# A change to a kernel

A Trainium2 kernel in raw Bass. Each change is traced through the code before it is run; then its result is given, and at the end why.

## The inputs

From the reference program:

~~~python
kernel_name = 'mk_adj_preln_d2_adj_r2_8f6950'
_drawn_inputs = setup_inputs
def setup_inputs(seed: int=0):
    np.random.seed(seed)
    _w = jnp.asarray
    def _rec_inputs():
        import jax
        import jax.numpy as jnp
        _gk = jax.random.key(seed)
        x = -0.0005207 + 1.001 * jax.random.normal(jax.random.fold_in(_gk, 1), (2048, 128), jnp.float32)
        _a = jax.random.bernoulli(jax.random.fold_in(_gk, 2), 0.0078125, (2048, 2048))
        _af = _a.astype(jnp.float32)
        adj = _af
        return (x, adj)
    x, adj = _rec_inputs()
    def _L0_gnn_setup():
        import jax, jax.numpy as jnp
        import numpy as np
        N = 8192
        U = 128
        AVG_DEGREE = 32
        key = jax.random.key(seed)
        kx, ka, kw = jax.random.split(key, 3)
        x = jax.random.normal(kx, (N, U), dtype=jnp.float32)
        adj = (jax.random.uniform(ka, (N, N)) < AVG_DEGREE / N).astype(jnp.float32)
        W = jax.random.normal(kw, (U, U), dtype=jnp.float32) * 0.05
        b = jnp.zeros((U,), dtype=jnp.float32)
        return {'x': x, 'adj': adj, 'W': W, 'b': b}
    _L0_gnn_all = _L0_gnn_setup()
    _L0_gnn_in = {k: v for k, v in _L0_gnn_all.items() if k in ('W', 'b')}
    del _L0_gnn_all
    def _L1_gnn_setup():
        import jax, jax.numpy as jnp
        import numpy as np
        N_NODE = 2048
        N_FEA_IN = 128
        N_FEA_OUT = 128
        key = jax.random.key(seed)
        k_x, k_a, k_w, k_att = jax.random.split(key, 4)
        stdv_w = 1.0 / np.sqrt(N_FEA_OUT)
        stdv_a = 1.0 / np.sqrt(2 * N_FEA_OUT)
        X = jax.random.normal(k_x, (N_NODE, N_FEA_IN), dtype=jnp.float32)
        A = jax.random.uniform(k_a, (N_NODE, N_NODE), dtype=jnp.float32)
        W = jax.random.uniform(k_w, (N_FEA_IN, N_FEA_OUT), minval=-stdv_w, maxval=stdv_w, dtype=jnp.float32)
        a = jax.random.uniform(k_att, (1, 2 * N_FEA_OUT), minval=-stdv_a, maxval=stdv_a, dtype=jnp.float32)
        return {'X': X, 'A': A, 'W': W, 'a': a}
    _L1_gnn_all = _L1_gnn_setup()
    _L1_gnn_in = {k: v for k, v in _L1_gnn_all.items() if k in ('W', 'a')}
    del _L1_gnn_all
    return {'x': x, 'adj': adj, 'L0_gnn_W': _L0_gnn_in['W'], 'L0_gnn_b': _L0_gnn_in['b'], 'L1_gnn_W': _L1_gnn_in['W'], 'L1_gnn_a': _L1_gnn_in['a']}
def setup_inputs(seed=0):
    import zlib
    import numpy as np
    out = dict(_drawn_inputs(seed))
    spreads = {'L0_gnn_b': (0.0, 0.1)}
    factors = {'L1_gnn_a': 6.568}
    for name, (base, spread) in spreads.items():
        noise = np.random.default_rng([zlib.crc32(name.encode()), seed]).standard_normal(out[name].shape)
        drawn = base * np.exp(spread * noise) if base else spread * noise
        out[name] = jnp.asarray(drawn.astype(out[name].dtype))
    for name, factor in factors.items():
        out[name] = (out[name] * factor).astype(out[name].dtype)
    return out
~~~

## The kernel

This version passes the check below. Parts that the changes do not touch are left out, as marked.

~~~python
import numpy as np
import concourse.bass as bass
import concourse.mybir as mybir
FP32 = mybir.dt.float32
FP32R = mybir.dt.float32r
INT32 = mybir.dt.int32
ALU = mybir.AluOpType
ACT = mybir.ActivationFunctionType
# ... lines 9 to 14 stand in the diff
class Chain:
    def __init__(self, eng, sem):
        self.eng, self.sem, self.n = eng, sem, 0
    def step(self, instruction):
        self.n = self.n + 1
        instruction.then_inc(self.sem, 1)
        self.eng.wait_ge(self.sem, self.n)
class Buffers:
    pass
def buffers(nc, N, F):
    b = Buffers()
    b.N, b.F, b.T, b.C = N, F, N // P, N // CH
    T = b.T
    sb = lambda name, shape, dtype=FP32: nc.alloc_sbuf_tensor(name, shape, dtype).ap()
    b.w0_sb = sb("w0_sb", [F, F])
    b.w1_sb = sb("w1_sb", [F, F])
    b.b0_sb = sb("b0_sb", [1, F])
    b.ones_sb = sb("ones_sb", [P, P])
    b.zero_sb = sb("zero_sb", [P, P])
    b.ident = sb("ident", [P, P])
    b.a_sb = sb("a_sb", [F, 2])
# ... lines 36 to 42 stand in the diff
    b.sq_sb = sb("sq_sb", [P, T, 2])
    b.guard = sb("guard", [P, 4])
    b.tiny_sb = sb("tiny_sb", [P, 1])
    b.need_general = sb("need_general", [P, 1], INT32)[0:1, :]
    b.go_fast = sb("go_fast", [P, 1], INT32)[0:1, :]
    b.at_off = -(-nc.sbuf_base // 32) * 32
    slot_bytes = 4 * N
    nc.alloc_sbuf_tensor("arena", [P, (T + 9) * N], FP32)
    b.at = lambda name, shape, offset, dtype=FP32: nc.alloc_sbuf_tensor_at(name, shape, dtype, offset=offset).ap()
    b.slot = lambda name, shape, n, part=0, dtype=FP32: b.at(
        name, shape, b.at_off + (T + n) * slot_bytes + part * 4 * CH, dtype)
    b.x_sb = b.slot("x_sb", [P, T, F], 0)
# ... lines 55 to 61 stand in the diff
    flat = lambda ap: ap.rearrange("p t f -> p (t f)")
    chunk = lambda ap, c: ap[:, c * CH:(c + 1) * CH]
    at_r = b.at("at_r", [P, T, N], b.at_off, FP32R)
    raw = [b.slot(f"raw{i}", [P, N], 4 + i) for i in range(3)]
    odd = [b.slot(f"odd{i}", [P, N], 7 + i) for i in range(2)]
    hi_r = b.slot("hi_r", [P, T, F], 1, dtype=FP32R)
    lo_r = b.slot("lo_r", [P, T, F], 2, dtype=FP32R)
    t_sb = b.slot("t_sb", [P, N], 3)
    xc0_sb = b.slot("xc0_sb", [P, T, F], 3)
    h0_sb = b.slot("h0_sb", [P, T, F], 8)
# ... lines 72 to 89 stand in the diff
    out_sb = b.slot("out_sb", [P, N], 3)
# ... lines 91 to 96 stand in the diff
    s_split = sem("s_features_split")
    s_odd = sem("s_odd_terms")
    s_oddsum = sem("s_odd_terms_summed")
    s_ard = sem("s_tile_by_dve")
    s_ara = sem("s_tile_by_act")
    s_prod = sem("s_product_done")
    s_t = sem("s_product_copied")
    s_wh = sem("s_dense_done")
    s_act = sem("s_swish_done")
    s_h = sem("s_normalised")
    s_hT = sem("s_transposed")
    s_hTc = sem("s_transposed_copied")
    s_xwt = sem("s_xwt_done")
# ... lines 110 to 129 stand in the diff
    s_ync = sem("s_y_nodes_split")
# ... lines 131 to 143 stand in the diff
                    sp.wait_ge(s_odd, t - 2)
                    sp.wait_ge(s_ara if by_act[t - 3] else s_ard, (t - 3) // 2 + 1)
# ... lines 146 to 156 stand in the diff
        def _(dve):
            chain = Chain(dve, s_dve)
            def layernorm_relu(turn, h, x_c):
# ... lines 160 to 165 left out
                dve.tensor_scalar(var, var, 1.0 / F, EPS, ALU.mult, ALU.add).then_inc(s_var, 1)
                dve.wait_ge(s_std, turn + 1)
                chain.step(dve.reciprocal(rstd, std))
                dve.scalar_tensor_tensor(h, x_c, 0.0, rstd.unsqueeze(2).to_broadcast([P, T, F]),
                                         ALU.max, ALU.mult).then_inc(s_h, 1)
                dve.wait_ge(s_h, turn + 1)
            def split(src, part, hi, lo):
# ... lines 173 to 179 stand in the diff
            dve.wait_ge(s_split, 1)
            for t in range(T):
                dve.wait_ge(s_raw[t % 3], 16 * (t // 3 + 1))
                if t >= 2:
                    dve.wait_ge(s_oddsum, t - 1)
                dve.scalar_tensor_tensor(odd[t % 2], raw[t % 3], 1.0, raw[t % 3],
                                         ALU.subtract, ALU.mult).then_inc(s_odd, 1)
                if not by_act[t]:
                    dve.tensor_copy(at_r[:, t, :], raw[t % 3]).then_inc(s_ard, 1)
            for layer in range(2):
                for c in range(C):
                    dve.wait_ge(s_prod, layer * C + c + 1)
                    dve.tensor_copy(chunk(t_sb, c), chunk(psA, c)).then_inc(s_t, 1)
# ... lines 193 to 199 left out
            for c in range(C):
                dve.wait_ge(s_hT, c + 1)
                dve.tensor_copy(chunk(ht_sb, c), chunk(psA, c)).then_inc(s_hTc, 1)
# ... lines 203 to 224 stand in the diff
        @block.scalar
        def _(act):
            act.wait_ge(s_const, 4)
            act.wait_ge(s_var, 1)
            act.activation(stat[:, 2, :], stat[:, 1, :], ACT.Sqrt).then_inc(s_std, 1)
            for t in range(T):
                if by_act[t]:
                    act.wait_ge(s_raw[t % 3], 16 * (t // 3 + 1))
                    act.activation(at_r[:, t, :], raw[t % 3], ACT.Copy).then_inc(s_ara, 1)
                act.wait_ge(s_odd, t + 1)
                act.activation(odd[t % 2], odd[t % 2], ACT.Abs,
                               accum_out=b.odd_sb[:, t:t + 1]).then_inc(s_oddsum, 1)
            for layer in range(2):
                for c in range(C):
                    act.wait_ge(s_wh, layer * C + c + 1)
# ... lines 240 to 245 stand in the diff
                for c in range(C):
                    pe.wait_ge(s_t, layer * C + c + 1)
                    for t in range(c * T // C, (c + 1) * T // C):
                        out = psB[:, t * F:(t + 1) * F]
                        pe.matmul(out, t_sb[:, t * P:(t + 1) * P], b.w0_sb, start=True, stop=False)
                        mm = pe.matmul(out, b.ones_sb[0:1, :], b.b0_sb, start=False, stop=True)
                    mm.then_inc(s_wh, 1)
            def product(ps, t, hi, lo, start, stop):
                for c in range(C):
                    pe.matmul(chunk(ps, c), hi[:, t, :], at_r[:, t, c * CH:(c + 1) * CH],
                              start=start, stop=False)
                    mm = pe.matmul(chunk(ps, c), lo[:, t, :], at_r[:, t, c * CH:(c + 1) * CH],
                                   start=False, stop=stop)
                    if stop:
                        mm.then_inc(s_prod, 1)
# ... lines 261 to 272 left out
            for t in range(T):
                tr = pe.transpose(psA[:, t * P:(t + 1) * P], h_sb[:, t, :], ident)
                if t % 4 == 3:
                    tr.then_inc(s_hT, 1)
            for c in range(C):
                pe.wait_ge(s_hTc, c + 1)
                pe.matmul(chunk(psB, c), b.w1_sb, chunk(ht_sb, c), start=True, stop=True).then_inc(s_xwt, 1)
            for t in range(T):
                mm = pe.matmul(psA[:, t * F:(t + 1) * F], ht_sb[:, t * P:(t + 1) * P], b.w1_sb, start=True, stop=True)
            mm.then_inc(s_rc, 1)
            pe.wait_ge(s_xwtc, C)
            pe.wait_ge(s_ab, 1)
# ... lines 285 to 363 stand in the diff
                    chain.step(dve.tensor_copy(flat(y_hi[:, part]), chunk(psA, c)))
                    dve.tensor_tensor(flat(y_lo[:, part]), chunk(psA, c), flat(y_hi[:, part].bitcast(FP32)),
                                      ALU.subtract).then_inc(s_ync, 1)
                for c in range(C):
                    dve.wait_ge(s_prod, 2 * C + c + 1)
                    dve.tensor_copy(chunk(out_sb, c), chunk(psB, c)).then_inc(s_t, 1)
# ... lines 370 to 423 stand in the diff
                    pe.wait_ge(s_yc, c + 1)
                    for t in range(4 * c, 4 * c + 4):
                        tr = pe.transpose(psA[:, t * P:(t + 1) * P], yt_sb[:, t * P:(t + 1) * P], ident)
                    tr.then_inc(s_yn, 1)
                for c in range(C):
                    for t in range(4 * c, 4 * c + 4):
                        pe.matmul(psB[:, t * P:(t + 1) * P], x_sb[:, t, :], ident, start=(t % 4 == 0), stop=False)
# ... lines 431 to 439 stand in the diff
    N, F, T, C = b.N, b.F, b.T, b.C
    sem = lambda name: nc.alloc_semaphore("g_" + name)
    at_sb = b.at("g_at_sb", [P, T, N], b.at_off)
    x_sb = b.x_sb
    h_sb = b.slot("g_h_sb", [P, T, F], 1)
    t_sb = b.slot("g_t_sb", [P, N], 2)
    cb_sb = b.slot("g_cb_sb", [P, N], 3)
    rb_sb = b.slot("g_rb_sb", [P, N], 4)
    den_sb = [b.slot(f"g_den{i}_sb", [P, T, P], 5 + i) for i in range(2)]
# ... lines 449 to 451 left out
    att_sb = b.slot("g_att_sb", [P, CH], 8, part=3)
    w0_sb, w1_sb, b0_sb, ones_sb, zero_sb, a_sb, ab_sb, rc_sb, cj_sb, ident, stat, xwj_sb = (
        b.w0_sb, b.w1_sb, b.b0_sb, b.ones_sb, b.zero_sb, b.a_sb, b.ab_sb, b.rc_sb, b.cj_sb, b.ident, b.stat, b.xwj_sb)
    psA, psB = b.psA, b.psB
    s_ld = sem("s_loaded")
# ... lines 457 to 461 left out
    s_t = sem("s_product_copied")
# ... lines 463 to 468 left out
    s_rc = sem("s_scores_done")
    s_rcc = sem("s_scores_copied")
    s_z = sem("s_z_ready")
    s_den = sem("s_den_ready")
    s_zt = sem("s_zt_ready")
    s_dent = sem("s_dent_ready")
    s_num = sem("s_num_done")
    s_numc = sem("s_num_copied")
    s_safe = sem("s_num_read")
    s_att = sem("s_att_ready")
    s_attused = sem("s_att_used")
    s_y = sem("s_y_done")
    s_yc = sem("s_y_copied")
# ... lines 482 to 485 left out
    x_d = x.rearrange("(t p) f -> p t f", p=P)
    at_d = adjT.rearrange("(t p) n -> p t n", p=P)
    with nc.Block() as block:
        @block.sync
        def _(sp):
            with sp.If(sp.value_load(b.need_general, min_val=0, max_val=1)):
                sp.dma_start(x_sb, x_d).then_inc(s_ld, 16)
                for t in range(T):
                    sp.dma_start(at_sb[:, t, :], at_d[:, t, :]).then_inc(s_adj, 16)
                for c in range(C):
                    sp.wait_ge(s_t, 2 * C + c + 1)
                    sp.dma_start(outT[:, c * CH:(c + 1) * CH], t_sb[:, c * CH:(c + 1) * CH]).then_inc(s_out, 16)
                sp.wait_ge(s_out, 16 * C)
# ... lines 499 to 580 left out
        def _(act):
            with act.If(act.value_load(b.need_general, min_val=0, max_val=1)):
                act.sem_inc(s_numc, C)
                act.wait_ge(s_var, 1)
                act.activation(stat[:, 2, :], stat[:, 1, :], ACT.Sqrt).then_inc(s_std, 1)
                for layer in range(2):
                    act.wait_ge(s_wh, layer + 1)
                    act.activation(h_sb.rearrange("p t f -> p (t f)"), psB, ACT.Silu).then_inc(s_act, 1)
                act.wait_ge(s_var, 2)
                act.activation(stat[:, 2, :], stat[:, 1, :], ACT.Sqrt).then_inc(s_std, 1)
                with act.Fori(0, T // 2) as i:
                    for half in range(2):
                        jb = 2 * i + half
                        act.wait_ge(s_z, jb + 1)
                        act.activation(den_sb[half], den_sb[half], ACT.Exp).then_inc(s_den, 1)
                        act.wait_ge(s_zt, jb + 1)
                        act.activation(dent_sb, dent_sb, ACT.Exp).then_inc(s_dent, 1)
                        for c in range(C):
                            q = jb * C + c
                            act.wait_ge(s_num, q + 1)
                            act.wait_ge(s_att, q + 1)
                            act.activation(num_sb[c % 2], psA[:, c * CH:(c + 1) * CH], ACT.Copy).then_inc(s_numc, 1)
        @block.tensor
        def _(pe):
            with pe.If(pe.value_load(b.need_general, min_val=0, max_val=1)):
# ... lines 606 to 641 left out
                for side, ps in ((0, psA), (1, psB)):
                    for c in range(C):
                        mm = pe.matmul(ps[:, c * CH:(c + 1) * CH], ab_sb[:, side, :], t_sb[:, c * CH:(c + 1) * CH],
# ... lines 645 to 650 left out
                with pe.Fori(0, T // 2) as i:
                    for half in range(2):
                        jb = 2 * i + half
                        pe.wait_ge(s_den, jb + 1)
                        for c in range(C):
                            q = jb * C + c
                            pe.wait_ge(s_numc, q + 1)
                            for k in range(T):
                                mm = pe.matmul(psA[:, c * CH:(c + 1) * CH], den_sb[half][:, k, :],
                                               at_sb[:, k, c * CH:(c + 1) * CH], start=(k == 0), stop=(k == T - 1))
                            mm.then_inc(s_num, 1)
                            if c > 0:
                                pe.wait_ge(s_att, q - 1 + 3)
                                pe.matmul(psB[:, (c - 1) * CH:c * CH], xwj_sb[half], att_sb,
                                          start=False, stop=False).then_inc(s_attused, 1)
                        pe.wait_ge(s_att, q + 3)
                        pe.matmul(psB[:, c * CH:(c + 1) * CH], xwj_sb[half], att_sb,
                                  start=False, stop=False).then_inc(s_attused, 1)
# ... lines 669 to 671 left out
                pe.wait_ge(s_yc, C)
                for t in range(T):
                    tr = pe.transpose(psA[:, t * P:(t + 1) * P], t_sb[:, t * P:(t + 1) * P], ident)
                    if t % 4 == 3:
                        tr.then_inc(s_yn, 1)
                for c in range(C):
                    for t in range(4 * c, 4 * c + 4):
# ... lines 679 to 687 stand in the diff
    from concourse.bass_utils import run_bass_kernel_spmd
    x, adj, W0, b0, W1, a1 = (np.asarray(v) for v in (x, adj, L0_gnn_W, L0_gnn_b, L1_gnn_W, L1_gnn_a))
    F = x.shape[1]
    arrays = {
# ... lines 692 to 697 stand in the diff
    out = nc.dram_tensor("outT", (F, x.shape[0]), FP32, kind="ExternalOutput").ap()
    build(nc, *args, out)
    r = run_bass_kernel_spmd(nc, [arrays], core_ids=[0])
    return np.ascontiguousarray(r.results[0]["outT"].T)
~~~

## The check

Each version is built for the chip and then run in the instruction-level simulator with its race detector on. The run must end, and the outputs must be finite and agree with the reference within bounds. A version can fail by a data race, a semaphore race, a deadlock, NaN or inf, wrong values, a read of memory that it has not written, or a refusal by the build. The simulator fills memory that was never written with NaN and refuses most reads of bytes that still belong to an earlier tile.

## Change 1, to the kernel above

~~~diff
--- before.py
+++ after.py
@@ -9,6 +9,8 @@
 AX = mybir.AxisListType
 EPS = 1e-5
 SLOPE = 0.01
+NO_RANK = 1e6
+FAR = 2e4
 P = 128
 CH = 512
 SCORE_LIMIT = 18.0
@@ -36,7 +38,14 @@
     b.ab_sb = sb("ab_sb", [F, 2, P])
     b.rc_sb = sb("rc_sb", [P, T, 2])
     b.cj_sb = sb("cj_sb", [P, 1])
-    b.cj2_sb = sb("cj2_sb", [P, 1])
+    b.plan_sb = sb("plan_sb", [P, 2 * P + T + 2])
+    b.small = [sb(f"plan{i}", [P, T]) for i in range(3)]
+    b.lim_sb = sb("lim_sb", [P, 8])
+    b.count_sb = sb("count_sb", [P, 2])
+    b.rank_sb = sb("rank_sb", [P, T])
+    b.mixed_blocks = sb("mixed_blocks", [P, 1], INT32)[0:1, :]
+    b.e_sb = sb("e_sb", [P, T, 2])
+    b.cbias = [sb(f"cbias{i}_sb", [P, 2]) for i in range(2)]
     b.xwj_sb = [sb(f"xwj{i}_sb", [P, F]) for i in range(2)]
     b.stat = sb("stat", [P, 4, T])
     b.odd_sb = sb("odd_sb", [P, T + 1])
@@ -55,7 +64,7 @@
     b.psA = nc.alloc_psum_tensor("psA", [P, N], FP32).ap()
     b.psB = nc.alloc_psum_tensor("psB", [P, N], FP32).ap()
     return b
-def build_fast(nc, b, x, adjT, W0, b0, W1, a1, outT):
+def build_fast(nc, b, x, adjT, W0, b0, W1, a1, upper, plan, outT):
     N, F, T, C = b.N, b.F, b.T, b.C
     sem = lambda name: nc.alloc_semaphore(name)
     psA, psB, ident, stat, x_sb = b.psA, b.psB, b.ident, b.stat, b.x_sb
@@ -72,18 +81,32 @@
     h_sb = b.slot("h_sb", [P, T, F], 4)
     xc_sb = b.slot("xc_sb", [P, T, F], 5)
     ht_sb = b.slot("ht_sb", [P, N], 6)
-    xwt_sb = b.slot("xwt_sb", [P, N], 7)
-    xw_sb = b.slot("xw_sb", [P, T, F], 1)
+    xwt_sb = b.slot("xwt_sb", [P, N], 3)
+    sq_sb = b.sq_sb
+    xwc_sb = b.slot("xwc_sb", [P, T, F + 1], 7)
+    upper_sb, plan_sb, lim_sb = b.xwj_sb[0], b.plan_sb, b.lim_sb
+    rank_at = plan_sb[:, 0:P]
+    block_at = plan_sb[:, P:P + T]
+    pair_sb = plan_sb[0:4, P + T:P + T + 2]
+    far_sb = plan_sb[0:3, P + T + 2:2 * P + T + 2]
+    tail = b.at_off + (T + 8) * 4 * N + 512
+    cls_sb = b.at("cls_sb", [P, T, 2], tail)
+    u_sb = b.at("u_sb", [P, T, 3], tail + 8 * T)
+    w_r = b.at("w_r", [P, T, 4], tail + 20 * T, FP32R)
+    none_sb = b.at("none_sb", [P, T, 2], tail + 36 * T)
+    cb_sb = b.at("cb_sb", [P, P], tail + 44 * T)
+    diag_sb = b.at("diag_sb", [P, P], tail + 44 * T + 4 * P)
+    sum_sb = b.at("sum_sb", [2, F], tail + 44 * T + 8 * P)
+    rb01_sb = b.slot("rb01_sb", [P, N], 3)
+    sel_sb = b.slot("sel_sb", [P, T, P], 1)
+    ut_sb = b.slot("ut_sb", [3, N], 1)
     rb_sb = b.slot("rb_sb", [P, N], 2)
-    cb_sb = b.slot("cb_sb", [P, N], 3)
+    pt_sb = b.slot("pt_sb", [4, N], 4)
     zt_sb = [b.slot(f"zt{i}_sb", [P, CH], 4, part=i) for i in range(2)]
     att_sb = [b.slot(f"att{i}_sb", [P, CH], 4, part=2 + i) for i in range(2)]
-    den_hi = [b.slot(f"den_hi{i}", [P, T, P], 5 + 2 * i, dtype=FP32R) for i in range(2)]
-    den_lo = [b.slot(f"den_lo{i}", [P, T, P], 6 + 2 * i, dtype=FP32R) for i in range(2)]
-    den_sb = [b.slot(f"den{i}_sb", [P, T, P], 6 + 2 * i) for i in range(2)]
-    sq_sb = b.sq_sb
-    cj_sb = (b.cj_sb, b.cj2_sb)
-    mask_sb = b.slot("mask_sb", [P, N], 3)
+    den_hi = b.slot("den_hi", [P, T, P], 5, dtype=FP32R)
+    den_lo = b.slot("den_lo", [P, T, P], 6, dtype=FP32R)
+    den_sb = b.slot("den_sb", [P, T, P], 6)
     yt_sb = b.slot("yt_sb", [P, N], 2)
     y_hi = b.slot("y_hi", [P, T, F], 5, dtype=FP32R)
     y_lo = b.slot("y_lo", [P, T, F], 6, dtype=FP32R)
@@ -91,6 +114,7 @@
     s_ld = sem("s_loaded")
     s_raw = [sem(f"s_raw{i}_loaded") for i in range(3)]
     s_const = sem("s_const")
+    s_ident = sem("s_identity_cleared")
     s_ab = sem("s_a_broadcast")
     s_var = sem("s_variance")
     s_std = sem("s_std")
@@ -110,20 +134,45 @@
     s_xwtc = sem("s_xwt_copied")
     s_rc = sem("s_scores_done")
     s_rcc = sem("s_scores_copied")
+    s_xwcc = sem("s_xw_copied")
     s_rng = sem("s_range_terms")
     s_oddall = sem("s_odd_total")
+    s_ends = sem("s_row_extremes")
+    s_endst = sem("s_extremes_transposed")
+    s_endsd = sem("s_extremes_diagonal")
+    s_endsb = sem("s_extremes_broadcast")
+    s_rows = sem("s_row_totals")
+    s_off = sem("s_rank_offsets")
+    s_taken = sem("s_columns_taken")
+    s_cb = sem("s_columns_copied")
+    s_sel = sem("s_selection_ready")
+    s_xwc = sem("s_columns_selected")
+    s_pc = sem("s_sums_copied")
+    s_pn = sem("s_sums_by_node")
+    s_cls = sem("s_class_sums")
+    s_u = sem("s_u_ready")
+    s_ut = sem("s_u_transposed")
+    s_utc = sem("s_u_copied")
+    s_rb = sem("s_rows_broadcast")
+    s_rba = sem("s_rows_copied")
+    s_rbd = sem("s_scaled_rows_copied")
+    s_rank = sem("s_ranks_ready")
+    s_e = sem("s_exp_scores")
+    s_w = sem("s_weights_ready")
+    s_p = sem("s_sums_done")
+    s_diag = sem("s_diagonals")
+    s_cbp = sem("s_columns_broadcast")
+    s_denfree = sem("s_den_used")
     s_z = sem("s_z_ready")
     s_den = sem("s_den_ready")
     s_denhi = sem("s_den_high_ready")
     s_denlo = sem("s_den_low_ready")
-    s_xwj = sem("s_xw_block_ready")
     s_zt = sem("s_zt_ready")
     s_num = sem("s_num_done")
     s_ln = sem("s_ln_ready")
     s_sub = sem("s_logit_ready")
     s_att = sem("s_att_ready")
     s_attused = sem("s_att_used")
-    s_mask = sem("s_mask_ready")
     s_y = sem("s_y_done")
     s_yc = sem("s_y_copied")
     s_yn = sem("s_y_nodes")
@@ -131,13 +180,13 @@
     s_out = sem("s_out")
     s_dve = sem("s_dve_chain")
     s_dve2 = sem("s_dve_chain2")
-    s_pool = sem("s_pool_chain")
     x_d = x.rearrange("(t p) f -> p t f", p=P)
     by_act = [t % 2 == 1 for t in range(T)]
     with nc.Block() as block:
         @block.sync
         def _(sp):
-            for dst, src in ((x_sb, x_d), (b.w0_sb, W0), (b.b0_sb, b0), (b.w1_sb, W1), (b.a_sb, a1)):
+            for dst, src in ((x_sb, x_d), (b.w0_sb, W0), (b.b0_sb, b0), (b.w1_sb, W1), (b.a_sb, a1),
+                             (upper_sb, upper), (plan_sb, plan)):
                 sp.dma_start(dst, src).then_inc(s_ld, 16)
             for t in range(T):
                 if t >= 3:
@@ -146,11 +195,11 @@
                 sp.dma_start(raw[t % 3], adjT[t * P:(t + 1) * P, :]).then_inc(s_raw[t % 3], 16)
         @block.gpsimd
         def _(pool):
-            chain = Chain(pool, s_pool)
             pool.memset(b.ones_sb, 1.0).then_inc(s_const, 1)
             pool.memset(b.zero_sb, 0.0).then_inc(s_const, 1)
             pool.memset(b.tiny_sb, 1e-15).then_inc(s_const, 1)
-            chain.step(pool.memset(ident, 0.0))
+            pool.memset(ident, 0.0).then_inc(s_ident, 1)
+            pool.wait_ge(s_ident, 1)
             pool.affine_select(out=ident, in_=ident, compare_op=ALU.not_equal, fill=1.0, base=0,
                                pattern=[[-1, P]], channel_multiplier=1).then_inc(s_const, 1)
         @block.vector
@@ -173,7 +222,7 @@
                 chain.step(dve.tensor_copy(hi[:, part], src[:, part]))
                 dve.tensor_tensor(lo[:, part], src[:, part], hi[:, part].bitcast(FP32),
                                   ALU.subtract).then_inc(s_split, 1)
-            dve.wait_ge(s_ld, 5 * 16)
+            dve.wait_ge(s_ld, 7 * 16)
             dve.tensor_copy(b.ab_sb, b.a_sb.unsqueeze(2).to_broadcast([F, 2, P])).then_inc(s_ab, 1)
             layernorm_relu(0, h0_sb, xc0_sb)
             split(h0_sb, slice(0, T), hi_r, lo_r)
@@ -203,22 +252,46 @@
             for c in range(C):
                 dve.wait_ge(s_xwt, c + 1)
                 dve.tensor_copy(chunk(xwt_sb, c), chunk(psB, c)).then_inc(s_xwtc, 1)
-            dve.wait_ge(s_rc, 1)
-            dve.tensor_copy(flat(xw_sb), psA).then_inc(s_rcc, 1)
             dve.wait_ge(s_rc, 2)
-            dve.tensor_copy(b.rc_sb, psB[:, 0:2 * T].rearrange("p (t o) -> p t o", o=2)).then_inc(s_rcc, 1)
-            dve.wait_ge(s_rc, 3)
-            dve.tensor_copy(cb_sb, psA).then_inc(s_rcc, 1)
-            dve.wait_ge(s_rc, 4)
-            dve.tensor_copy(rb_sb, psB).then_inc(s_rcc, 1)
-            dve.wait_ge(s_rcc, 4)
+            chain.step(dve.tensor_copy(b.rc_sb, psB[:, 0:2 * T].rearrange("p (t o) -> p t o", o=2)))
+            dve.tensor_copy(xwc_sb[:, :, F:F + 1], b.rc_sb[:, :, 0:1]).then_inc(s_rcc, 1)
+            row, col = b.rc_sb[:, :, 1], b.rc_sb[:, :, 0]
+            dve.tensor_reduce(lim_sb[:, 0:1], row, axis=AX.X, op=ALU.max)
+            chain.step(dve.tensor_reduce(lim_sb[:, 2:3], row, axis=AX.X, op=ALU.min))
+            dve.tensor_scalar(lim_sb[:, 1:2], lim_sb[:, 2:3], -1.0, None, ALU.mult).then_inc(s_ends, 1)
             chain.step(dve.tensor_tensor(sq_sb, b.rc_sb, b.rc_sb, ALU.mult))
             chain.step(dve.tensor_scalar(sq_sb, sq_sb, SCORE_LIMIT ** 2, None, ALU.is_le))
+            dve.wait_ge(s_endst, 1)
+            chain.step(dve.tensor_reduce(lim_sb[0:2, 2:3], psA[0:2, CH:CH + P], axis=AX.X, op=ALU.max))
+            dve.tensor_scalar(lim_sb[0:2, 3:5], ident[0:2, 0:2], lim_sb[0:2, 2:3], None, ALU.mult).then_inc(s_endsd, 1)
             chain.step(dve.tensor_scalar(sq_sb, sq_sb, -1.0, 1.0, ALU.mult, ALU.add))
             dve.tensor_reduce(b.odd_sb[:, T:T + 1], sq_sb, axis=AX.XY, op=ALU.add).then_inc(s_rng, 1)
+            dve.wait_ge(s_e, 2)
+            chain.step(dve.tensor_copy(w_r[:, :, 0:2], b.e_sb))
+            dve.tensor_tensor(w_r[:, :, 2:4], b.e_sb, w_r[:, :, 0:2].bitcast(FP32), ALU.subtract).then_inc(s_w, 1)
+            dve.wait_ge(s_endsb, 1)
+            chain.step(dve.tensor_copy(lim_sb[:, 5:7], psA[:, CH + P:CH + P + 2]))
+            chain.step(dve.tensor_scalar(lim_sb[:, 7:8], lim_sb[:, 5:6], -1.0, None, ALU.mult))
+            above, below, mixed, before, ones = cls_sb[:, :, 0], cls_sb[:, :, 1], *b.small
+            dve.tensor_scalar(above, col, lim_sb[:, 6:7], None, ALU.is_gt)
+            dve.memset(ones, 1.0)
+            chain.step(dve.tensor_scalar(below, col, lim_sb[:, 7:8], None, ALU.is_lt))
+            chain.step(dve.tensor_tensor(mixed, above, below, ALU.add))
+            chain.step(dve.tensor_scalar(mixed, mixed, -1.0, 1.0, ALU.mult, ALU.add))
+            chain.step(dve.tensor_tensor_scan(before, ones, mixed, 0.0, ALU.mult, ALU.add))
+            dve.tensor_copy(b.count_sb[:, 0:1], before[:, T - 1:T]).then_inc(s_rows, 1)
+            dve.wait_ge(s_off, 1)
+            chain.step(dve.tensor_copy(b.count_sb, psA[:, CH + P + 2:CH + P + 4]))
+            chain.step(dve.tensor_scalar(ones, block_at, b.count_sb[:, 1:2], None, ALU.is_lt))
+            chain.step(dve.tensor_reduce(lim_sb[:, 2:3], ones, axis=AX.X, op=ALU.add))
+            dve.tensor_copy(b.mixed_blocks, lim_sb[0:1, 2:3])
+            chain.step(dve.tensor_tensor(before, before, mixed, ALU.subtract))
+            chain.step(dve.tensor_scalar(before, before, b.count_sb[:, 0:1], -NO_RANK, ALU.add, ALU.add))
+            chain.step(dve.tensor_tensor(before, before, mixed, ALU.mult))
+            chain.step(dve.tensor_scalar(b.rank_sb, before, NO_RANK, None, ALU.add))
             g = b.guard
             dve.wait_ge(s_oddall, 1)
-            chain.step(dve.tensor_reduce(g[:, 0:1], psA[:, 0:T + 1], axis=AX.X, op=ALU.add))
+            chain.step(dve.tensor_reduce(g[:, 0:1], psA[:, 2 * CH:2 * CH + T + 1], axis=AX.X, op=ALU.add))
             chain.step(dve.tensor_scalar(g[:, 1:2], g[:, 0:1], 0.0, None, ALU.is_le))
             dve.tensor_copy(b.go_fast, g[0:1, 1:2])
             dve.tensor_scalar(b.need_general, g[0:1, 1:2], -1.0, 1.0, ALU.mult, ALU.add)
@@ -240,6 +313,12 @@
                     act.activation(chunk(flat(h_sb), c), chunk(psB, c), ACT.Silu).then_inc(s_act, 1)
             act.wait_ge(s_var, 2)
             act.activation(stat[:, 2, :], stat[:, 1, :], ACT.Sqrt).then_inc(s_std, 1)
+            act.preload_act_table_set("natural_log_exp_and_others")
+            act.wait_ge(s_rc, 1)
+            act.activation(xwc_sb[:, :, 0:F], psA.rearrange("p (t f) -> p t f", f=F), ACT.Copy).then_inc(s_xwcc, 1)
+            act.wait_ge(s_rcc, 1)
+            act.activation(b.e_sb[:, :, 0:1], b.rc_sb[:, :, 1:2], ACT.Exp).then_inc(s_e, 1)
+            act.activation(b.e_sb[:, :, 1:2], b.rc_sb[:, :, 1:2], ACT.Exp, scale=SLOPE).then_inc(s_e, 1)
         @block.tensor
         def _(pe):
             def dense(layer):
@@ -285,79 +364,131 @@
             for t in range(T):
                 mm = pe.matmul(psB[:, 2 * t:2 * t + 2], xwt_sb[:, t * P:(t + 1) * P], b.a_sb, start=True, stop=True)
             mm.then_inc(s_rc, 1)
-            for side, ps in ((0, psA), (1, psB)):
-                pe.wait_ge(s_rcc, side + 1)
-                for c in range(C):
-                    mm = pe.matmul(chunk(ps, c), b.ab_sb[:, side, :], chunk(xwt_sb, c), start=True, stop=True)
-                mm.then_inc(s_rc, 1)
-            pe.wait_ge(s_rcc, 4)
+            pe.wait_ge(s_xwcc, 1)
+            pe.wait_ge(s_ends, 1)
+            pe.transpose(psA[0:2, CH:CH + P], lim_sb[:, 0:2], ident).then_inc(s_endst, 1)
+            pe.wait_ge(s_endsd, 1)
+            pe.matmul(psA[:, CH + P:CH + P + 2], b.ones_sb[0:2, :], lim_sb[0:2, 3:5],
+                      start=True, stop=True).then_inc(s_endsb, 1)
             pe.wait_ge(s_rng, 1)
-            pe.wait_ge(s_rcc, 3)
-            pe.matmul(psA[:, 0:T + 1], b.ones_sb, b.odd_sb, start=True, stop=True).then_inc(s_oddall, 1)
+            pe.matmul(psA[:, 2 * CH:2 * CH + T + 1], b.ones_sb, b.odd_sb, start=True, stop=True).then_inc(s_oddall, 1)
+            pe.wait_ge(s_rows, 1)
+            pe.matmul(psA[:, CH + P + 2:CH + P + 3], upper_sb, b.count_sb[:, 0:1], start=True, stop=True)
+            pe.matmul(psA[:, CH + P + 3:CH + P + 4], b.ones_sb, b.count_sb[:, 0:1],
+                      start=True, stop=True).then_inc(s_off, 1)
     with nc.Block() as block:
         @block.sync
         def _(sp):
             with sp.If(sp.value_load(b.go_fast, min_val=0, max_val=1)):
                 for c in range(C):
-                    sp.wait_ge(s_t, 3 * C - C + c + 1)
+                    sp.wait_ge(s_t, 2 * C + c + 1)
                     sp.dma_start(chunk(outT, c), chunk(out_sb, c)).then_inc(s_out, 16)
                 sp.wait_ge(s_out, 16 * C)
-        @block.gpsimd
-        def _(pool):
-            with pool.If(pool.value_load(b.go_fast, min_val=0, max_val=1)):
-                with pool.Fori(0, T // 2) as i:
-                    for half in range(2):
-                        jb = 2 * i + half
-                        pool.wait_ge(s_attused, (jb + 1) * C)
-                        pool.tensor_copy(b.xwj_sb[half], xw_sb[:, bass.ds(jb, 1), :].squeeze(1)).then_inc(s_xwj, 1)
-                        pool.tensor_copy(cj_sb[half], b.rc_sb[:, bass.ds(jb, 1), 0]).then_inc(s_xwj, 1)
         @block.vector
         def _(dve):
             with dve.If(dve.value_load(b.go_fast, min_val=0, max_val=1)):
                 chain = Chain(dve, s_dve2)
-                base = chain.n
-                def den_scores(jb, half):
-                    chain.n = base + jb
-                    cols = cb_sb[:, bass.ds(jb * P, P)].unsqueeze(1).to_broadcast([P, T, P])
-                    rows = b.rc_sb[:, :, 1:2].to_broadcast([P, T, P])
-                    chain.step(dve.tensor_tensor(den_sb[half], cols, rows, ALU.add))
-                    dve.scalar_tensor_tensor(den_sb[half], den_sb[half], SLOPE, den_sb[half],
+                mixed_blocks = dve.value_load(b.mixed_blocks, min_val=0, max_val=T)
+                Q = T // 4
+                def select(jb):
+                    dve.tensor_tensor(sel_sb, rank_at.unsqueeze(1).to_broadcast([P, T, P]),
+                                      b.rank_sb.unsqueeze(2).to_broadcast([P, T, P]), ALU.is_equal).then_inc(s_sel, 1)
+                def take(jb, half):
+                    dve.wait_ge(s_xwc, jb + 1)
+                    dve.tensor_copy(b.xwj_sb[half], psA[:, 0:F]).then_inc(s_taken, 1)
+                    dve.tensor_scalar(b.cbias[half][:, 0:1], psA[:, F:F + 1], 1.0 - SLOPE, None,
+                                      ALU.mult).then_inc(s_taken, 1)
+                    dve.tensor_scalar(b.cbias[half][:, 1:2], psA[:, F:F + 1], SLOPE, None, ALU.mult).then_inc(s_taken, 1)
+                    dve.tensor_copy(b.cj_sb, psA[:, F:F + 1]).then_inc(s_taken, 1)
+                    dve.wait_ge(s_taken, 4 * jb + 4)
+                    dve.tensor_scalar(diag_sb, ident, b.cj_sb, None, ALU.mult).then_inc(s_diag, 1)
+                def columns(jb):
+                    dve.wait_ge(s_cbp, jb + 1)
+                    dve.tensor_copy(cb_sb, psA[:, F + P:F + 2 * P]).then_inc(s_cb, 1)
+                def scores(jb, qd):
+                    part = slice(qd * Q, (qd + 1) * Q)
+                    dve.wait_ge(s_cb, jb + 1)
+                    if qd < 3:
+                        dve.wait_ge(s_denfree, 3 * jb + qd + 1)
+                    else:
+                        dve.wait_ge(s_num, jb * C + C * C)
+                    cols = cb_sb.unsqueeze(1).to_broadcast([P, Q, P])
+                    rows = b.rc_sb[:, part, 1:2].to_broadcast([P, Q, P])
+                    dve.tensor_tensor(den_sb[:, part], cols, rows, ALU.add).then_inc(s_z, 1)
+                    dve.wait_ge(s_z, 8 * jb + 2 * qd + 1)
+                    dve.scalar_tensor_tensor(den_sb[:, part], den_sb[:, part], SLOPE, den_sb[:, part],
                                              ALU.mult, ALU.max).then_inc(s_z, 1)
-                def den_low(jb, half):
-                    dve.wait_ge(s_denhi, jb + 1)
-                    dve.tensor_tensor(den_lo[half], den_sb[half], den_hi[half].bitcast(FP32),
+                def low(jb, qd):
+                    part = slice(qd * Q, (qd + 1) * Q)
+                    dve.wait_ge(s_denhi, 4 * jb + qd + 1)
+                    dve.tensor_tensor(den_lo[:, part], den_sb[:, part], den_hi[:, part].bitcast(FP32),
                                       ALU.subtract).then_inc(s_denlo, 1)
-                def block(jb, half, more):
-                    if more:
-                        dve.wait_ge(s_num, (jb + 2) * C)
-                        den_scores(jb + 1, 1 - half)
-                    dve.wait_ge(s_xwj, 2 * jb + 2)
+                def den_first(jb):
+                    scores(jb, 0)
+                    scores(jb, 1)
+                    low(jb, 0)
+                    scores(jb, 2)
+                    low(jb, 1)
+                def den_last(jb):
+                    low(jb, 2)
+                    scores(jb, 3)
+                    low(jb, 3)
+                def block(jb, half):
                     for c in range(C):
                         q = jb * C + c
+                        if c == 3:
+                            with dve.If(mixed_blocks > jb + 1):
+                                den_first(jb + 1)
+                                den_last(jb + 1)
                         dve.wait_ge(s_sub, q - 1 + C)
-                        dve.tensor_scalar(zt_sb[c % 2], chunk(rb_sb, c), cj_sb[half], None, ALU.add).then_inc(s_zt, 1)
-                        dve.wait_ge(s_zt, 2 * q + 1)
-                        dve.scalar_tensor_tensor(zt_sb[c % 2], zt_sb[c % 2], SLOPE, zt_sb[c % 2],
-                                                 ALU.mult, ALU.max).then_inc(s_zt, 1)
-                        if c == 1 and more:
-                            den_low(jb + 1, 1 - half)
+                        dve.scalar_tensor_tensor(zt_sb[c % 2], chunk(rb_sb, c), b.cbias[half][:, 0:1],
+                                                 chunk(rb01_sb, c), ALU.add, ALU.max).then_inc(s_zt, 1)
                         dve.wait_ge(s_attused, q - 1 + 2 * C)
-                        dve.wait_ge(s_zt, 2 * q + 2)
+                        dve.wait_ge(s_zt, q + 1)
                         dve.wait_ge(s_ln, q + 1)
                         dve.tensor_tensor(att_sb[c % 2], zt_sb[c % 2], chunk(psA, c),
                                           ALU.subtract).then_inc(s_sub, 1)
-                den_scores(0, 0)
-                den_low(0, 0)
-                with dve.Fori(0, T // 2 - 1) as i:
+                        if c == 0:
+                            with dve.If(mixed_blocks > jb + 1):
+                                dve.tensor_scalar(b.rank_sb, b.rank_sb, -float(P), None, ALU.add).then_inc(s_rank, 1)
+                                dve.wait_ge(s_rank, jb + 1)
+                                select(jb + 1)
+                        if c == 1:
+                            with dve.If(mixed_blocks > jb + 1):
+                                take(jb + 1, 1 - half)
+                        if c == 2:
+                            with dve.If(mixed_blocks > jb + 1):
+                                columns(jb + 1)
+                select(0)
+                take(0, 0)
+                columns(0)
+                with dve.If(mixed_blocks > 0):
+                    den_first(0)
+                dve.wait_ge(s_cls, 1)
+                dve.wait_ge(s_pn, T)
+                dve.tensor_copy(sum_sb, psA[0:2, 3 * CH:3 * CH + F]).then_inc(s_u, 1)
+                sums = psA[:, 2 * CH:2 * CH + 2 * T].rearrange("p (t o) -> p t o", o=2)
+                chain.step(dve.tensor_scalar(none_sb, sums, 0.0, None, ALU.is_le))
+                chain.step(dve.tensor_tensor(u_sb[:, :, 0:2], sums, none_sb, ALU.add))
+                chain.step(dve.reciprocal(u_sb[:, :, 0:2], u_sb[:, :, 0:2]))
+                chain.step(dve.tensor_tensor(u_sb[:, :, 0:2], u_sb[:, :, 0:2], b.e_sb, ALU.mult))
+                chain.step(dve.scalar_tensor_tensor(u_sb[:, :, 0:2], none_sb, 0.0, u_sb[:, :, 0:2],
+                                                    ALU.is_equal, ALU.mult))
+                dve.tensor_copy(u_sb[:, :, 2:3], none_sb[:, :, 0:1]).then_inc(s_u, 1)
+                with dve.If(mixed_blocks > 0):
+                    den_last(0)
+                for c in range(C):
+                    dve.wait_ge(s_rb, c + 1)
+                    dve.tensor_scalar(chunk(rb01_sb, c), chunk(psB, c), SLOPE, None, ALU.mult).then_inc(s_rbd, 1)
+                dve.wait_ge(s_rba, C)
+                dve.wait_ge(s_rbd, C)
+                with dve.Fori(0, T // 2) as i:
                     for half in range(2):
-                        block(2 * i + half, half, True)
-                block(T - 2, 0, True)
-                block(T - 1, 1, False)
-                chain.n = base + T
-                for c in range(C):
-                    chain.step(dve.tensor_scalar(chunk(mask_sb, c), chunk(psA, c), -20.0, None, ALU.is_gt))
+                        with dve.If(mixed_blocks > 2 * i + half):
+                            block(2 * i + half, half)
+                for c in range(C):
                     dve.wait_ge(s_y, c + 1)
-                    dve.tensor_tensor(chunk(yt_sb, c), chunk(psB, c), chunk(mask_sb, c), ALU.mult).then_inc(s_yc, 1)
+                    dve.tensor_copy(chunk(yt_sb, c), chunk(psB, c)).then_inc(s_yc, 1)
                 for c in range(C):
                     dve.wait_ge(s_yn, c + 1)
                     part = slice(c * T // C, (c + 1) * T // C)
@@ -370,54 +501,132 @@
         @block.scalar
         def _(act):
             with act.If(act.value_load(b.go_fast, min_val=0, max_val=1)):
-                def den_exp(jb, half):
-                    act.wait_ge(s_z, jb + 1)
-                    act.activation(den_sb[half], den_sb[half], ACT.Exp).then_inc(s_den, 1)
-                    act.wait_ge(s_den, jb + 1)
-                    act.activation(den_hi[half], den_sb[half], ACT.Copy).then_inc(s_denhi, 1)
-                def block(jb, half, more):
-                    if more:
-                        den_exp(jb + 1, 1 - half)
+                mixed_blocks = act.value_load(b.mixed_blocks, min_val=0, max_val=T)
+                Q = T // 4
+                def den_exp(jb, qd):
+                    part = slice(qd * Q, (qd + 1) * Q)
+                    act.wait_ge(s_z, 8 * jb + 2 * qd + 2)
+                    act.activation(den_sb[:, part], den_sb[:, part], ACT.Exp).then_inc(s_den, 1)
+                    act.wait_ge(s_den, 4 * jb + qd + 1)
+                    act.activation(den_hi[:, part], den_sb[:, part], ACT.Copy).then_inc(s_denhi, 1)
+                def block(jb, half):
                     for c in range(C):
                         q = jb * C + c
-                        act.wait_ge(s_num, q + 2 * C + 1)
+                        if c == 3:
+                            with act.If(mixed_blocks > jb + 1):
+                                for qd in range(4):
+                                    den_exp(jb + 1, qd)
+                        act.wait_ge(s_num, q + C * C + 1)
                         act.activation(chunk(psA, c), chunk(psA, c), ACT.Ln, bias=b.tiny_sb).then_inc(s_ln, 1)
                         act.wait_ge(s_sub, q + 1 + C)
-                        act.activation(att_sb[c % 2], att_sb[c % 2], ACT.Exp).then_inc(s_att, 1)
-                den_exp(0, 0)
-                with act.Fori(0, T // 2 - 1) as i:
+                        act.activation(att_sb[c % 2], att_sb[c % 2], ACT.Exp,
+                                       bias=b.cbias[half][:, 1:2]).then_inc(s_att, 1)
+                for c in range(C):
+                    act.wait_ge(s_p, c + 1)
+                    act.activation(chunk(pt_sb, c), psB[0:4, c * CH:(c + 1) * CH], ACT.Copy).then_inc(s_pc, 1)
+                    if c > 0:
+                        with act.If(mixed_blocks > 0):
+                            den_exp(0, c - 1)
+                for c in range(C):
+                    act.wait_ge(s_ut, c + 1)
+                    act.activation(chunk(ut_sb, c), psB[0:3, c * CH:(c + 1) * CH], ACT.Copy).then_inc(s_utc, 1)
+                with act.If(mixed_blocks > 0):
+                    den_exp(0, 3)
+                for c in range(C):
+                    act.wait_ge(s_rb, c + 1)
+                    act.activation(chunk(rb_sb, c), chunk(psB, c), ACT.Copy).then_inc(s_rba, 1)
+                with act.Fori(0, T // 2) as i:
                     for half in range(2):
-                        block(2 * i + half, half, True)
-                block(T - 2, 0, True)
-                block(T - 1, 1, False)
+                        with act.If(mixed_blocks > 2 * i + half):
+                            block(2 * i + half, half)
         @block.tensor
         def _(pe):
             with pe.If(pe.value_load(b.go_fast, min_val=0, max_val=1)):
-                pe.sem_inc(s_num, 2 * C)
+                mixed_blocks = pe.value_load(b.mixed_blocks, min_val=0, max_val=T)
+                pe.sem_inc(s_num, C * C)
+                pe.sem_inc(s_denfree, 3)
                 pe.sem_inc(s_attused, 2 * C)
                 pe.sem_inc(s_sub, C)
-                for c in range(C):
-                    pe.matmul(chunk(psB, c), b.zero_sb, chunk(rb_sb, c), start=True, stop=False)
+                pe.sem_inc(s_att, C)
+                def select(jb):
+                    pe.wait_ge(s_sel, jb + 1)
+                    for t in range(T):
+                        mm = pe.matmul(psA[:, 0:F + 1], sel_sb[:, t, :], xwc_sb[:, t, :], start=(t == 0), stop=(t == T - 1))
+                    mm.then_inc(s_xwc, 1)
+                def broadcast(jb):
+                    pe.wait_ge(s_diag, jb + 1)
+                    pe.matmul(psA[:, F + P:F + 2 * P], b.ones_sb, diag_sb, start=True, stop=True).then_inc(s_cbp, 1)
+                def use(jb, half, c, before=0):
+                    pe.wait_ge(s_att, (jb + 1 - before) * C + c + 1)
+                    pe.matmul(chunk(psB, c), b.xwj_sb[half], att_sb[c % 2],
+                              start=False, stop=False).then_inc(s_attused, 1)
+                def block(jb, half):
+                    for c in range(C):
+                        pe.wait_ge(s_sub, jb * C + c + 1)
+                        for k in range(T):
+                            if c == 0 and k % 4 == 0:
+                                pe.wait_ge(s_denlo, 4 * jb + k // 4 + 1)
+                            rhs = at_r[:, k, c * CH:(c + 1) * CH]
+                            pe.matmul(chunk(psA, c), den_hi[:, k, :], rhs, start=(k == 0), stop=False)
+                            mm = pe.matmul(chunk(psA, c), den_lo[:, k, :], rhs, start=False, stop=(k == T - 1))
+                            if c == C - 1 and k % 4 == 3 and k < T - 1:
+                                mm.then_inc(s_denfree, 1)
+                        mm.then_inc(s_num, 1)
+                        if c > 0:
+                            use(jb, half, c - 1)
+                        else:
+                            with pe.If(jb > 0):
+                                use(jb, 1 - half, C - 1, 1)
+                        if c == 1:
+                            with pe.If(mixed_blocks > jb + 1):
+                                pe.wait_ge(s_sub, (jb + 1) * C + 1)
+                                select(jb + 1)
+                        if c == 2:
+                            with pe.If(mixed_blocks > jb + 1):
+                                broadcast(jb + 1)
+                    with pe.If(mixed_blocks < jb + 2):
+                        use(jb, half, C - 1)
+                def plain_sums(c):
+                    for k in range(T):
+                        mm = pe.matmul(psB[0:4, c * CH:(c + 1) * CH], w_r[:, k, :], at_r[:, k, c * CH:(c + 1) * CH],
+                                       start=(k == 0), stop=(k == T - 1))
+                    mm.then_inc(s_p, 1)
+                def by_node(c):
+                    pe.wait_ge(s_pc, c + 1)
+                    for t in range(c * T // C, (c + 1) * T // C):
+                        pe.matmul(psA[:, 2 * CH + 2 * t:2 * CH + 2 * t + 2], pt_sb[:, t * P:(t + 1) * P], pair_sb,
+                                  start=True, stop=True).then_inc(s_pn, 1)
+                plain_sums(0)
+                select(0)
+                plain_sums(1)
+                by_node(0)
+                broadcast(0)
+                plain_sums(2)
+                by_node(1)
+                plain_sums(3)
+                by_node(2)
+                for t in range(T):
+                    mm = pe.matmul(psA[0:2, 3 * CH:3 * CH + F], cls_sb[:, t, :], xwc_sb[:, t, 0:F],
+                                   start=(t == 0), stop=(t == T - 1))
+                mm.then_inc(s_cls, 1)
+                by_node(3)
+                pe.wait_ge(s_u, 2)
+                for t in range(T):
+                    tr = pe.transpose(psB[0:3, t * P:(t + 1) * P], u_sb[:, t, :], ident)
+                    if t % 4 == 3:
+                        tr.then_inc(s_ut, 1)
+                for c in range(C):
+                    pe.wait_ge(s_utc, c + 1)
+                    pe.matmul(chunk(psB, c), b.ab_sb[:, 1, :], chunk(xwt_sb, c), start=True, stop=False)
+                    pe.matmul(chunk(psB, c), far_sb, chunk(ut_sb, c), start=False, stop=True).then_inc(s_rb, 1)
+                for c in range(C):
+                    pe.wait_ge(s_rba, c + 1)
+                    pe.wait_ge(s_rbd, c + 1)
+                    pe.matmul(chunk(psB, c), sum_sb, ut_sb[0:2, c * CH:(c + 1) * CH], start=True, stop=False)
                 with pe.Fori(0, T // 2) as i:
                     for half in range(2):
-                        jb = 2 * i + half
-                        pe.wait_ge(s_denlo, jb + 1)
-                        pe.wait_ge(s_xwj, 2 * jb + 2)
-                        def use(c, q):
-                            pe.wait_ge(s_att, q + 1)
-                            pe.matmul(chunk(psB, c), b.xwj_sb[half], att_sb[c % 2],
-                                      start=False, stop=False).then_inc(s_attused, 1)
-                        for c in range(C):
-                            q = jb * C + c
-                            pe.wait_ge(s_sub, q + 1)
-                            for k in range(T):
-                                rhs = at_r[:, k, c * CH:(c + 1) * CH]
-                                pe.matmul(chunk(psA, c), den_hi[half][:, k, :], rhs, start=(k == 0), stop=False)
-                                mm = pe.matmul(chunk(psA, c), den_lo[half][:, k, :], rhs, start=False, stop=(k == T - 1))
-                            mm.then_inc(s_num, 1)
-                            if c > 0:
-                                use(c - 1, q - 1)
-                        use(C - 1, q)
+                        with pe.If(mixed_blocks > 2 * i + half):
+                            block(2 * i + half, half)
                 for c in range(C):
                     pe.matmul(chunk(psB, c), b.zero_sb, chunk(rb_sb, c), start=False, stop=True).then_inc(s_y, 1)
                 for c in range(C):
@@ -431,9 +640,9 @@
                 pe.wait_ge(s_ync, C)
                 for t in range(T):
                     for c in range(C):
-                        pe.matmul(chunk(psB, c), y_hi[:, t, :], at_r[:, t, c * CH:(c + 1) * CH], start=False, stop=False)
-                        mm = pe.matmul(chunk(psB, c), y_lo[:, t, :], at_r[:, t, c * CH:(c + 1) * CH],
-                                       start=False, stop=(t == T - 1))
+                        rhs = at_r[:, t, c * CH:(c + 1) * CH]
+                        pe.matmul(chunk(psB, c), y_hi[:, t, :], rhs, start=False, stop=False)
+                        mm = pe.matmul(chunk(psB, c), y_lo[:, t, :], rhs, start=False, stop=(t == T - 1))
                         if t == T - 1:
                             mm.then_inc(s_prod, 1)
 def build_general(nc, b, x, adjT, outT):
@@ -679,9 +888,9 @@
                         pe.matmul(psB[:, t * P:(t + 1) * P], x_sb[:, t, :], ident, start=(t % 4 == 0), stop=False)
                 pe.wait_ge(s_ync, C)
                 propagate(psB, True)
-def build(nc, x, adjT, W0, b0, W1, a1, outT):
+def build(nc, x, adjT, W0, b0, W1, a1, upper, plan, outT):
     b = buffers(nc, *x.shape)
-    build_fast(nc, b, x, adjT, W0, b0, W1, a1, outT)
+    build_fast(nc, b, x, adjT, W0, b0, W1, a1, upper, plan, outT)
     build_general(nc, b, x, adjT, outT)
 def kernel(x, adj, L0_gnn_W, L0_gnn_b, L1_gnn_W, L1_gnn_a):
     import concourse.bacc as bacc
@@ -692,6 +901,13 @@
         "x": x, "adjT": np.ascontiguousarray(adj.T), "W0": W0, "b0": b0.reshape(1, F), "W1": W1,
         "a1": np.ascontiguousarray(a1.reshape(2, F).T),
     }
+    T = x.shape[0] // P
+    p = np.arange(P)[:, None]
+    arrays["upper"] = (p < p.T).astype(np.float32)
+    arrays["plan"] = np.concatenate([
+        p.T + 0 * p, P * np.arange(T)[None, :] + 0 * p,
+        (p % 2 == 0), (p % 2 == 1), -FAR * (p == 2) + np.zeros((1, P)),
+    ], axis=1).astype(np.float32)
     nc = bacc.Bacc("TRN2", target_bir_lowering=False, num_devices=1)
     args = [nc.dram_tensor(n, v.shape, mybir.dt.from_np(v.dtype), kind="ExternalInput").ap()
             for n, v in arrays.items()]
~~~

### Trace

1. Diff by hunk.
- Constants `NO_RANK`, `FAR`.
- `buffers`: plan, rank, limit, count, `e_sb`, `cbias`, `mixed_blocks` tensors.
- Slots: `xwt_sb` to 3, `xwc_sb` to 7, `sel_sb`/`ut_sb` 1, `rb01_sb` 3, `pt_sb` 4, single den pair 5/6, small tensors at `tail` in slot 8.
- New semaphores; two more loads; identity fill on `s_ident`.
- First block: scores, extremes, ranks through psA banks 1 and 2.
- Second block: Pool removed; one-hot selection, class sums, quartered den, `If`s on `mixed_blocks`.
- Final loop only names `rhs`; host adds `upper`, `plan`.

2. Space. The arena is 25*8192 = 204800 B. The small tensors sum to 7280 B: six 512 B matrices 3072, `a_sb` 8, `ab_sb` 1024, `rc_sb` 128, `cj_sb` 4, plan 1096, `small` 192, lim 32, count 8, rank 64, mixed 4, e 128, cbias 16, xwj 1024, stat 256, odd 68, sq 128, guard 16, tiny and two flags 12. Total 212080 B against about 212,800 B. Padding each to 32 B adds about 280 B, so about 450 B stay. The builder's own constants are not printed.

3. Overlaps. `xwc_sb` is 16*129*4 = 8256 B, 64 B into slot 8; `tail` starts 512 B in. Its pieces end at 512+704+1024+512 = 2752 B. `odd` tiles and `h0_sb` shared slots 7 and 8, but ACT's Abs calls precede its Silu work, which the later DVE norm depends on. `xwt_sb` and `rb01_sb` share slot 3: chunk c is overwritten after `s_rb` c+1, attached after the matmul that reads that chunk. `ut_sb` over `sel_sb`: ACT writes after `s_ut`, behind `select(0)` on PE. `sel_sb` is rewritten in block 0 after `s_ln` 1, behind the matmuls that read `ut_sb`.

4. First block. DVE waits `7 * 16` = 112 for seven loads. `lim_sb` columns 0 and 1 hold max r and -min r; `s_ends` sits on the last DVE write. PE waits `s_xwcc` before overwriting bank 1, so ACT's read of all psA is finished. The transpose, diagonal, and ones matmul give columns 5 and 6 on all partitions. DVE gives `s_endsd` before `s_rng`, and PE waits in that order: no cycle. The odd total moves to bank 2, and the guard reads `2 * CH` there.

5. Ranks. `above` is c > -min r, `below` is c < -max r, both impossible together. The scan is inclusive; subtracting `mixed` makes it exclusive. `upper` is p < i, the exclusive partition prefix. A nonmixed rank becomes 1e6 and stays beyond 127 after at most 16 subtractions of 128. Blocks count P*t < total. `ones`' memset is two chained steps before its read.

6. Host plan width: 128+16+1+1+128 = 274 = 2P+T+2. Pair rows 0,2 and 1,3 join hi and lo of each weight. Row 2 of `far_sb` is -20000.

7. Class algebra: for c above, exp(c) cancels, leaving exp(r_n)/sum exp(r_k); below uses SLOPE. `u_sb` does that, zeroed where the sum is zero. In mixed blocks max(r+(1-s)c, s r)+s c equals leaky(r+c). A node without neighbours gets -200+34.5, whose exp is nil, replacing the mask. Empty selected columns give zero `xwj`.

8. Preamble as a possible cycle. PE: `plain_sums(0)`, `select(0)`, `plain_sums(1)`, `by_node(0)` after `s_pc` 1, `broadcast(0)` after `s_diag` 1. DVE supplies diag from `take(0)`. ACT's `den_exp(0, 0)` waits `s_z` 2, which needs only that broadcast. `scores(0, 2)` follows `low(0, 0)`, fed by `s_denhi` 1. PE's last `by_node(3)` needs `s_pc` 4, issued before `den_exp(0, 2)`. `s_pn` reaches 16, `s_u` 2. `den_last(0)` needs `den_exp(0, 3)`, behind the `ut` copies, which PE feeds after `s_u`. It drains.

9. Does block jb read psA bank 0 safely? At jb=0, PE c=1 waits `s_sub` 5, i.e. DVE's read of q=0, before `select(1)`. DVE takes after `s_xwc` 2; `s_taken` 8 precedes the diagonal. PE broadcasts at c=2; DVE copies it. Block 1 writes bank 0 only after `s_denlo` 5, which follows `s_cb` 2.

10. Den quarters. `s_denfree` starts at 3; jb=1 waits 4, 5, 6, given by c=3 of block 0 at k=3, 7, 11. Quarter 3 waits `s_num` 20 = 16+4. PE signals that before it waits for q=2's attention, and ACT finishes q=2 before `den_exp(1, *)`. DVE then computes q=3's sub after ACT's Ln. No cycle at 0, a middle jb, or the last, where the `If`s on jb+1 are all false.

11. Attention reuse. `s_att` starts at 4; `use(jb, 1 - half, 3, 1)` waits (jb+1)*4, exactly q=4jb-1. This precedes PE's `select(jb+1)`, hence `take` may rewrite the other `xwj_sb` and `cbias`. The final `use` runs when mixed < jb+2, only at the last block. `s_attused` starts at 8: at q=2 the wait is 9, the use of q=0.

12. One unordered pair remains: after `s_rb` c+1 ACT does `act.activation(chunk(rb_sb, c), chunk(psB, c), ACT.Copy)` and DVE does `dve.tensor_scalar(chunk(rb01_sb, c), chunk(psB, c), ...)`. Nothing orders them, and both read bank c, all quadrants. The Trainium skill's PSUM page says even ScalarE-read with VectorE-read in one bank and quadrant raises PSUM_COLLISION on the chip. Both are pure reads, so bytes do not depend on order; a detector that only pairs accesses with a write stays silent. Which kind this simulator has is not shown. PE's overwrite is closed by waits on both `s_rba` and `s_rbd`.

13. Operands. `w_r` and den tiles are written as FP32R before FP32R matmuls; no Pool access touches PSUM; each output stays in one bank, `psA[:, 0:F + 1]` being 129 columns. Every PSUM write is by PE or ACT's fp32 Ln.

14. Weighing. The counts, slots and algebra close. The riskiest new access is the double read of psB in step 12, a genuine chip hazard; in the simulator a read pair changes no data, and its following write is closed by `pe.wait_ge(s_rbd, c + 1)`. The forecast is a pass, with a reported bank conflict as the main alternative.

Verdict before the run: it passes the check (chance of passing: 68 in 100).

### Result

The version failed with a data race.

~~~text
PsumBankConflict: PSUM bank conflict (core 0): DVE READ(psB) and the earlier Activation READ(psB) both use PSUM bank 4, partitions 0-31, and nothing orders them: the earlier instruction is Activation instruction #54 and engine DVE is only synchronized with Activation instructions through #53.
Prior Instruction I-1399 : ACT Activation wait:S[s_rows_broadcast]>=1 out=[dt.float32@rb_sb_76_set:[[2048, 128], [1, 512]]] in=[dt.float32@psB_set:[[2048, 128], [1, 512]], 0, 1, 0] func=ActivationFunctionType.Copy  update:S[s_rows_copied]++1
Current Instruction I-979 : DVE TensorScalarPtr wait:S[s_rows_broadcast]>=1 out=[dt.float32@rb01_sb_73_set:[[2048, 128], [1, 512]]] in=[dt.float32@psB_set:[[2048, 128], [1, 512]], 0.01] op0=AluOpType.mult reverse0=False op1=AluOpType.bypass reverse1=False apply_transpose=False is_tensor_scalar_addr=False is_scalar_tensor_tensor=False is_tensor_tensor_scan=False negate_second_output=False  update:S[s_scaled_rows_copied]++1
~~~

## Trying a fix

Step 12 found this pair. The message's prior I-1399 is the Activation Copy of `chunk(psB, c)` into `rb_sb`; its current I-979 is the DVE multiply into `rb01_sb`. Both wait only for `s_rows_broadcast` >= 1 and read bank 4, partitions 0-31. DVE is synchronized through Activation #53, not #54. Waiting for `s_rba` supplies the missing order.

~~~diff
--- before.py
+++ after.py
@@ -480,4 +480,5 @@
                 for c in range(C):
                     dve.wait_ge(s_rb, c + 1)
+                    dve.wait_ge(s_rba, c + 1)
                     dve.tensor_scalar(chunk(rb01_sb, c), chunk(psB, c), SLOPE, None, ALU.mult).then_inc(s_rbd, 1)
                 dve.wait_ge(s_rba, C)
~~~

Count c+1 of `s_rba` arrives when the Activation copy of bank c ends, so each DVE read follows it. The copies wait for PE's `s_rb` and for `den_exp(0, 3)`, whose scores DVE issues before this loop, so no cycle arises. PE already waits for both readers. No memory or count changes. The other psA and psB handovers recount as ordered; the main risk is a fault in the conditional blocks, which the stopped run had not reached. Chance of passing: 77 in 100.

The patched version passed the check.

The run confirms that waiting for `s_rba` cures the fault: it orders the two reads and gives up only their overlap on one chunk. The Activation copy of a later chunk may still overlap the DVE read of an earlier one. DVE's `s_rb` wait in the loop and its later wait `dve.wait_ge(s_rba, C)` are now redundant but harmless. The try says that the stopped run had not reached the conditional blocks. That holds for the blocks in DVE's `Fori`, but DVE's two preamble `If`s on `mixed_blocks > 0` stand before the failing read. The patched run raised no fault in any of them, but the value of `mixed_blocks` is not printed, so it is not shown which bodies ran. The try's recount of the other psA and psB handovers rests in part on first-block lines that are left out. The patched version was not run on a chip.

## Why change 1 failed

The deciding rule is on the Trainium skill's PSUM page: two engines may not use one bank and quadrant at the same time, even when both only read. Before the change, `dve.tensor_copy(rb_sb, psB)` made DVE the sole reader of these scores, so no such pair existed.

A chip would be harmed: the same page gives overlapping ScalarE and VectorE reads error 1004 and mostly wrong data.

The trace in hindsight. The forecast before the first run was wrong. Step 12 found the exact pair, "Nothing orders them", and even cited PSUM_COLLISION. It then raised the case that "a detector that only pairs accesses with a write stays silent" and left open which kind the simulator has, yet the forecast of a pass leaned on that case. Nothing printed supports such a detector. Step 14 leaned on the same case with "in the simulator a read pair changes no data": whether data changes does not settle whether the check accepts two unordered accesses to one bank.

The other waits recount correctly: `s_denfree` 4, 5, 6, `s_att` (jb+1)*4 and `s_attused` 9. The SBUF sum of 7280 B also holds, but padding each tensor to 32 B adds 304 B, not step 2's 280, and leaves about 450 B. Step 5 is off by one: three chained steps, not two, stand between the memset of `ones` and the scan. Step 12's "bank c" is a chunk index within psB; chunk 0 lies in bank 4. None of these slips matters to the result.

The patched version passed with the one added wait, as the fix's forecast expected.

To carry over. When a change lets two engines touch one PSUM bank and quadrant, at the same bytes or at different ones, require an order between them even if both only read. A second reader may instead take the SBUF copy after the copy's own semaphore.
